# A change to a kernel

A Trainium2 kernel in raw Bass. Each change is traced through the code before it is run; then its result is given, and at the end why.

## The inputs

From the reference program:

~~~python
kernel_name = 'mk_macaron_d2_jaxref_r8_4740b2'
~~~

The reference program's inputs, by name, type and shape:

~~~text
L0_attn_x: float32 [1, 2048, 128]
L0_attn_time_decay: float32 [1, 1, 128]
L0_attn_time_first: float32 [1, 1, 128]
L0_attn_time_mix_k: float32 [1, 1, 128]
L0_attn_time_mix_v: float32 [1, 1, 128]
L0_attn_time_mix_r: float32 [1, 1, 128]
L0_attn_Wk: float32 [128, 128]
L0_attn_Wv: float32 [128, 128]
L0_attn_Wr: float32 [128, 128]
L0_attn_Wo: float32 [128, 128]
L0_ffn_router_w: float32 [128, 8]
L0_ffn_router_b: float32 [8]
L0_ffn_w1: float32 [8, 128, 512]
L0_ffn_b1: float32 [8, 512]
L0_ffn_w2: float32 [8, 512, 128]
L0_ffn_b2: float32 [8, 128]
L1_attn_gamma: float32 [128]
L1_attn_w_qkv: float32 [128, 3072]
L1_attn_w_out: float32 [1024, 128]
L1_ffn_w_gate: int32 [384, 128]
L1_ffn_w_up: int32 [384, 128]
L1_ffn_w_down: int32 [128, 384]
~~~

## The kernel

This version passes the check below. Parts that the changes do not touch are left out, as marked.

~~~python
import concourse.bass as bass
from concourse import mybir
from concourse.alu_op_type import AluOpType as ALU
from contextlib import ExitStack
fp32 = mybir.dt.float32
fp32r = mybir.dt.float32r
int32 = mybir.dt.int32
ACT = mybir.ActivationFunctionType
AX = mybir.AxisListType
ds = bass.ds
C = 128
T = 2048
CH = 512
NC = T // CH
NT = T // 128
TPC = CH // 128
E, H0 = 8, 512
HT0 = H0 // 128
UNITS = E * HT0
HEADS, DH = 16, 64
PAIRS = HEADS // 2
H1 = 384
HT1 = H1 // 128
GROUPS = NT // 2
LN_EPS = 1e-5
RMS_EPS = 1e-12
QUANT_SCALE = 1.0 / 127.0
SCORE_SCALE = DH ** -0.5
NO_STATE = -1e38
EXCLUDE = -3.0e38
LAG = 4
PV_LAG = 3
PRIME = 1
PAIRS_OF_MAXIMA = ((0, 1, 1, 1, 1, 1, 1, 2), (1,) * 8, (1,) * 8, (1,) * 8)
PAIR_AT = ([(it, 0) for it in range(8)] + [(it, 1) for it in range(8)]
           + [(it, half) for it in range(8, NT) for half in range(2)])
MAXIMA = 2 * NT
FIRST_MAXIMA = 8 + TPC
V_STEPS = NT // TPC
V_SPLIT = ((0, 3), (1, 0))
SCALE_GROUP = 3
COPY_GROUP = 2
ACC = GROUPS // 2
PIECES = 4
PIECE = CH // PIECES
MOVES_HI, MOVES_LO = 4, 2
SPARE = (((4, "turn", 1), (5, "sums", 0), (7, "out", 0)),
# ... lines 48 to 50 left out
LOW_QK = {(3, 4): 0, (3, 6): 1}
LATE_LOW = {0: 2, 2: 3}
LATE_QK = 1
LAST_ADD = 7
TURN_END = 5
END_SUMS, END_INVERT, END_SCALE, END_OUT = 4, 5, 6, 7
END_TURN, END_LATE_OUT, END_LATE_ADD = 3, 5, 6
TICKS = 2 * NC * UNITS
TAIL = LAG + 6
HEAD_START = 18
NORMS = ((0, 0), (0, 1), (0, 2), (1, 0), (0, 3), (1, 1), (2, 0), (1, 2), (2, 1), (1, 3), (2, 2), (2, 3))
ROUTE_AT = (-18, 0, 22, 60, 98, 136, 174, 193)
RWKV_AT = (40, 78, 116, 154)
WEIGHTS_AT = (-6, -2, 2, 6, 10, 14, 18, 22)
MOST = 112
WEIGHT_PARTS = ((0, 1), (1, 2), (2, 4), (4, 8))
N_MEAN, N_CEN, N_SQR, N_VAR, N_STD, N_REC, N_SPREAD, N_OUT = 0, 1, 2, 5, 6, 7, 10, 11
R_HIGH, R_LOGITS, R_LOW, R_TOP, R_SECOND, R_EXP, R_GATES, R_TURN, R_ROWS = 12, 13, 13, 14, 15, 16, 17, 20, 21
K_DIFF, K_MIX, K_PROJECT, K_EVICT = 12, (13, 14, 15), (15, 16, 18), (16, 17, 19)
K_MAX, K_F1, K_F2, K_Q, K_E1, K_E2 = 17, 18, 19, 20, 21, 22
K_EXP = (20, 21, 22, 23)
# ... lines 72 to 74 left out
def macaron_kernel(nc, a, out, g_scratch, l_scratch, r_scratch):
    ctx = ExitStack()
    with ctx:
        def sb(name, shape, dt=fp32, where=ctx):
            return where.enter_context(nc.sbuf_tensor(name, shape, dt))
        def sem(name):
            return ctx.enter_context(nc.semaphore(name))
# ... lines 82 to 136 left out
        ka = [sb(f"ka{i}", [128, T], fp32r, two) for i in range(2)]
        kb = [sb(f"kb{i}", [DH + 1, T], fp32r, two) for i in range(2)]
        qa = [sb(f"qa{i}", [128, T], fp32r, two) for i in range(2)]
        qb = [sb(f"qb{i}", [DH + 1, T], fp32r, two) for i in range(2)]
# ... lines 141 to 152 left out
        m_part = sb("m_part", [128, NT, 2], where=two)
        m_col = [sb(f"m_col{i}", [128, NT], where=two) for i in range(2)]
# ... lines 155 to 168 left out
        low_half = p_raw[:, 0:ACC, :, :].rearrange("p g n b -> p (g n b)")
        high_half = p_raw[:, ACC + 1:GROUPS + 1, :, :].rearrange("p g n b -> p (g n b)")
# ... lines 171 to 175 left out
        ps = ctx.enter_context(nc.psum_tensor("ps", [128, 8, CH], fp32))
# ... lines 177 to 207 left out
        qkw_hi, qkw_lo, vw_hi, vw_lo = sem("qkw_hi"), sem("qkw_lo"), sem("vw_hi"), sem("vw_lo")
        v_ps, v_out, v_hi, v_lo = sem("v_ps"), sem("v_out"), sem("v_hi"), sem("v_lo")
        proj_ps, hi_done, lo_done = sem("proj_ps"), sem("hi_done"), sem("lo_done")
        hi_moved = [sem("hi_moved0"), sem("hi_moved1")]
        lo_moved = [[sem(f"lo_moved{i}{j}") for j in range(2)] for i in range(2)]
        m_ready, mt_ps, mt_done, m_loaded = sem("m_ready"), sem("mt_ps"), sem("mt_done"), sem("m_loaded")
        st_ps, raw_done, ph_done, pl_done, pv_done = (
            sem("st_ps"), sem("raw_done"), sem("ph_done"), sem("pl_done"), sem("pv_done"))
        s_ps, s_max = sem("s_ps"), sem("s_max")
# ... lines 217 to 224 left out
        def chunk(c):
            return ds(c * CH, CH)
        def sums_bank(c):
            return 6 + c % 2
        def spare_bank(c):
            return 6 + (c + 1) % 2
        def chunk_of(head, c):
            return NC * head + c
        def before(head, c, by):
            c -= by
            while c < 0:
                head, c = head - 1, c + NC
            return head, c
        def exists(head):
            return not isinstance(head, int) or head >= 0
        def wait_hi_moved(eng, head, par, n):
            eng.wait_ge(hi_moved[par], 16 * MOVES_HI * (2 * (head - par) + n + 1))
        def wait_lo_moved(eng, head, par, n):
            eng.wait_ge(lo_moved[par][n % 2], 16 * MOVES_LO * (head - par + n // 2 + 1))
        def slots(g):
            return p_raw[:, g if g < ACC else g + 1, :, :].rearrange("p n b -> p b n")
        def spare_plan(head, c, par, project, has_next):
            plan = []
            for at, kind, n in SPARE[c]:
                if kind == "v" and not (project and par == 0):
                    continue
                if kind == "qk" and not project:
                    continue
                if kind == "turn" and n == 0 and not has_next:
                    continue
                if kind == "turn" and n == 1 and isinstance(head, int) and head == 0:
                    continue
                if kind == "sums" and not exists(before(head, c, 1)[0]):
                    continue
                if kind == "out" and not exists(before(head, c, 2)[0]):
                    continue
                plan.append((at, kind, n))
            return plan
        def wait_x(eng, k, c):
            if k == 0:
                eng.wait_ge(x_loaded[c], 16)
            elif k == 2:
                eng.wait_ge(rwkv_added, c + 1)
            elif k == 1 or k == 3:
                eng.wait_ge(y_add, E * ((k // 2) * NC + c + 1))
            else:
                eng.wait_ge(x_ready, PRIME + NC * (k - 4) + c + 1)
        def norm_index(k, c):
            return NORMS.index((k, c))
        def earlier_norms(i, rwkv):
            return sum((k == 1) == rwkv for k, _ in NORMS[:i])
        CONST = 3 + E + 2
        L1_CONST = 5
        @block.sync
        def _(sp):
# ... lines 280 to 325 left out
            def maxima_row(head, par, part):
                sp.wait_ge(mt_done, 2 * head + part + 1)
                cols = slice(0, CH) if part == 0 else slice(CH, T)
                sp.dma_start(qb[par][DH:DH + 1, cols].bitcast(fp32), m_t[0:TPC if part == 0 else NT - TPC, :].bitcast(fp32)).then_inc(m_loaded, 16)
            def store_sums(head, c):
                sp.wait_ge(l_done, chunk_of(head, c) + 1)
                sp.dma_start(l_scratch[ds(head, 1), chunk(c)], l_row[:, :]).then_inc(l_stored, 16)
            def load_sums(head, c):
                sp.wait_ge(l_stored, 16 * (chunk_of(head, c) + 1))
                sp.dma_start(l_col[:, c % 2, :], l_scratch[ds(head, 1), chunk(c)].rearrange("a (p t) -> (a p) t", p=128)).then_inc(l_loaded, 16)
# ... lines 336 to 341 left out
            def move_high(head, par, n, hi):
                sp.wait_ge(hi_done, chunk_of(head, n) + 1)
                cols = chunk(n)
                for dst, src in ((qa[par][0:DH, cols], hi[0:DH, :]), (qa[par][DH:128, cols], hi[0:DH, :]),
                                 (ka[par][DH:128, cols], hi[DH:128, :]), (kb[par][0:DH, cols], hi[DH:128, :])):
                    sp.dma_start(dst.bitcast(fp32), src).then_inc(hi_moved[par], 16)
            def move_low(head, par, n, lo):
                sp.wait_ge(lo_done, chunk_of(head, n) + 1)
                cols = chunk(n)
                for dst, src in ((ka[par][0:DH, cols], lo[DH:128, :]), (qb[par][0:DH, cols], lo[0:DH, :])):
                    sp.dma_start(dst.bitcast(fp32), src).then_inc(lo_moved[par][n % 2], 16)
            def load_qk(head):
                for s in range(2):
                    sp.dma_start(qk_raw[:, s, :],
                                  a["w_qkv"][:, ds(head * DH + s * HEADS * DH, DH)]).then_inc(qk_loaded, 16)
            def load_v(pair):
                sp.dma_start(wv_raw[:, :], a["w_qkv"][:, ds(pair * 2 * DH + 2 * HEADS * DH, 2 * DH)]).then_inc(wv_loaded, 16)
            def load_o(head, par):
                for rows in (slice(0, DH), slice(DH, 128)):
                    sp.dma_start(w_o[par][rows, :], a["w_out"][ds(head * DH, DH), :]).then_inc(wo_loaded, 16)
            def window(pair, par, project, late_project, qk_after, v_after):
                head = 2 * pair + par
                last = isinstance(head, int) and head == HEADS - 1
                for c in range(NC):
                    scaled, summed = before(head, c, 2), before(head, c, 1)
                    if c == 0 and late_project:
                        move_high(head + 1, 1 - par, 2, qk_hi)
                        move_low(head + 1, 1 - par, 2, qk_low[0])
                    if exists(scaled[0]) and not (last and c > 0):
                        store_inverse(*scaled)
                        load_inverse(*scaled)
                    if c == 0 and late_project:
                        move_high(head + 1, 1 - par, 3, qk_hi)
                        move_low(head + 1, 1 - par, 3, qk_low[1])
                    if c == 0 and not (isinstance(head, int) and head == 0):
                        maxima_row(head, par, 1)
                    if c == 2 and not last:
                        if qk_after:
                            sp.wait_ge(qkw_lo, head + 3)
                            load_qk(head + 3)
                        if v_after:
                            sp.wait_ge(vw_lo, pair + 2)
                            load_v(pair + 2)
                        if not (isinstance(head, int) and head == 0):
                            sp.wait_ge(out_ps, NC * head)
                        load_o(head + 1, 1 - par)
                    if c == NC - 1 and project:
                        move_high(head + 2, par, 0, qk_hi)
                        move_low(head + 2, par, 0, qk_low[0])
                    if exists(summed[0]) and not last:
                        store_sums(*summed)
                        load_sums(*summed)
                    if c == 1 and not last:
                        maxima_row(head + 1, 1 - par, 0)
                    if c == NC - 1 and project:
                        move_high(head + 2, par, 1, qk_hi)
                        move_low(head + 2, par, 1, qk_low[1])
            load_qk(0)
            load_v(0)
            load_o(0, 0)
            sp.wait_ge(qkw_lo, 1)
            load_qk(1)
            for head in range(2):
                for n in range(NC):
                    at = NC * head + n
                    move_high(head, head, n, low_half[:, chunk(at)])
                    move_low(head, head, n, high_half[:, chunk(at)])
            sp.wait_ge(qkw_lo, 2)
            load_qk(2)
            sp.wait_ge(vw_lo, 1)
            load_v(1)
            maxima_row(0, 0, 0)
            maxima_row(0, 0, 1)
            window(0, 0, True, False, True, False)
            window(0, 1, True, True, True, True)
            for pair in range(1, PAIRS - 2):
# ... lines 418 to 423 left out
            for c in range(NC):
                sp.wait_ge(x_ready, PRIME + NC * 2 + c + 1)
                sp.dma_start(out[:, chunk(c)], x[:, chunk(c)]).then_inc(stored, 16)
            sp.wait_ge(stored, 16 * NC)
# ... lines 428 to 534 left out
            def window(pair, par, project):
                head = 2 * pair + par
                last = isinstance(head, int) and head == HEADS - 1
                for c in range(NC):
                    for g in range(GROUPS):
                        low_part(head, c, g)
                        if g == SCALE_GROUP:
                            scaled = before(head, c, 2)
                            if exists(scaled[0]) and not (last and c > 0):
                                scale(*scaled)
                        if (c, g) == V_SPLIT[par] and (par == 0 or project):
                            low_v(head + 1, 1 - par)
                        if (c, g) == (1, 1) and project:
                            low_qk_weights(par, head + 2)
                            if par == 0:
                                low_v_weights(pair + 1)
            def attention():
                low_qk_weights(0, 0)
                low_v_weights(0)
                low_qk_weights(1, 1)
                low_v(0, 0)
                window(0, 0, True)
                window(0, 1, True)
                for pair in range(1, PAIRS - 1):
                    window(pair, 0, True)
                    window(pair, 1, True)
                window(PAIRS - 1, 0, False)
                window(PAIRS - 1, 1, False)
# ... lines 563 to 566 left out
        def _(pe):
# ... lines 568 to 687 left out
            def quant_ffn(k, before):
# ... lines 689 to 709 left out
                down(NC - 1)
            def project_qk(par, c, bank):
                w_hi_ = qk_h[par][:, :, :].rearrange("p a d -> p (a d)")
                w_lo_ = qk_l[par][:, :, :].rearrange("p a d -> p (a d)")
                split_product(ps[:, bank, :], w_hi_, w_lo_, x_h[:, chunk(c)], x_l[:, chunk(c)], True, True).then_inc(proj_ps, 1)
            def project_v(b, bank):
                for t in range(TPC):
                    tile = slice((TPC * b + t) * 128, (TPC * b + t) * 128 + 128)
                    o = ps[:, bank, t * 128:t * 128 + 128]
                    mm(o, x_h[:, tile], wv_hl[:, 1, :], start=True, stop=False)
                    mm(o, x_h[:, tile], wv_hl[:, 0, :], start=False, stop=False)
                    last = mm(o, x_l[:, tile], wv_hl[:, 0, :], start=False, stop=True)
                last.then_inc(v_ps, 1)
            def score_pair(head, par, q):
                it, half = PAIR_AT[q]
                if q == PAIR_AT.index((0, half)):
                    wait_hi_moved(pe, head, par, 2 * half + 1)
                    for n in (2 * half, 2 * half + 1):
                        wait_lo_moved(pe, head, par, n)
                pe.wait_ge(s_max, PRIME + MAXIMA * head + q)
                for b in range(2):
                    last = mm(ps[:, 4 + b, :], qa[par][:, it * 128:it * 128 + 128], ka[par][:, chunk(2 * half + b)],
                              start=True, stop=True)
                last.then_inc(s_ps, 1)
            def turn_maxima(head, par, part, bank):
                tiles = slice(0, TPC) if part == 0 else slice(TPC, NT)
                pe.wait_ge(m_ready, 2 * head + part + 1)
                mm(ps[0:tiles.stop - tiles.start, bank, 0:128], m_col[par][:, tiles], ident[:, :],
                   start=True, stop=True).then_inc(mt_ps, 1)
            def scores_t(head, par, c, g):
                n = GROUPS * chunk_of(head, c) + g
                if g == 0 and c < 2:
                    pe.wait_ge(m_loaded, 16 * (2 * head + c + 1))
                if not (isinstance(n, int) and n < 2):
                    pe.wait_ge(raw_done, n - 1)
                    pe.wait_ge(ph_done, n - 1)
                for j in range(2):
                    jt = 2 * g + j
                    st = ps[:, 2 * (g % 2) + j, :]
                    mm(st, ka[par][:, jt * 128:jt * 128 + 128], qa[par][:, ds(c * CH, CH)], start=True, stop=False)
                    last = mm(st, kb[par][:, jt * 128:jt * 128 + 128], qb[par][:, ds(c * CH, CH)], start=False, stop=True)
                last.then_inc(st_ps, 1)
            def values(head, par, c, g):
                n = GROUPS * chunk_of(head, c) + g
                if c == 0 and g == 0:
                    pe.wait_ge(v_lo, head + 1)
                pe.wait_ge(ph_done, n + 1)
                pe.wait_ge(pl_done, n + 1)
                bank = sums_bank(c)
                def high(j, start, stop):
                    return mm(ps[:, bank, :], v_hl[:, par, 2 * g + j, :], p_h[:, g % 4, j, :], start=start, stop=stop)
                def low(j):
                    return mm(ps[0:DH, bank, :], v_hl[:, par, 2 * g + j, 0:DH], p_l[:, g % 4, j, :], start=False, stop=False)
                high(0, g == 0, False)
                low(0)
                low(1)
                high(1, False, g == GROUPS - 1).then_inc(pv_done, 1)
# ... lines 767 to 775 left out
            def evicted(head, pair, c, kind, n):
                k = chunk_of(head, c)
                if kind == "turn":
                    pe.wait_ge(mt_done, 2 * (head + 1 - n) + n + 1)
                elif kind == "sums":
                    pe.wait_ge(l_done, k)
                elif kind == "out":
                    pe.wait_ge(out_add, k - 1)
                elif kind == "v":
                    pe.wait_ge(v_out, V_STEPS * (pair + 1) + n + 1)
                elif kind == "qk":
                    pe.wait_ge(hi_done, NC * (head + 2) + n + 1)
                    pe.wait_ge(lo_done, NC * (head + 2) + n + 1)
            def main_chunk(pair, par, c, has_next, project, late_project):
                head = 2 * pair + par
                last = isinstance(head, int) and head == HEADS - 1
                plan = [] if last else spare_plan(head, c, par, project, has_next)
                pairs = iter(range(sum(map(sum, PAIRS_OF_MAXIMA[:c])), MAXIMA))
                for g in range(GROUPS):
                    scores_t(head, par, c, g)
                    maxima = PAIRS_OF_MAXIMA[c][g] if has_next else 0
                    if maxima > 0:
                        score_pair(head + 1, 1 - par, next(pairs))
                    if g == PV_LAG:
                        if c > 0:
                            then = (head, pair, c - 1)
# ... lines 802 to 809 left out
                        if last and c > 0:
                            pe.wait_ge(x_ready, PRIME + NC + c - 1) if c > 1 else pe.wait_ge(out_add, NC * (HEADS - 1))
                    if g >= PV_LAG:
                        values(head, par, c, g - PV_LAG)
                    elif exists(before(head, c, 1)[0]):
                        earlier = before(head, c, 1)
                        values(earlier[0], par if c > 0 else 1 - par, earlier[1], GROUPS - PV_LAG + g)
                    if maxima > 1:
                        score_pair(head + 1, 1 - par, next(pairs))
                    if c == 0 and g == LATE_QK and late_project:
                        spare = spare_bank(NC - 1)
                        evicted(head - 1, pair + par - 1, NC - 1, "qk", 2)
# ... lines 822 to 846 left out
                    if last:
# ... lines 848 to 852 left out
                        if g == END_SUMS:
                            if c == 0:
                                pe.wait_ge(mt_done, 2 * HEADS)
                            else:
                                pe.wait_ge(o_done, chunk_of(head, c))
# ... lines 858 to 864 left out
            def end_out(i, bank):
# ... lines 866 to 868 left out
                mm(ps[:, bank, :], w_o[0 if i == 0 else 1][:, :], o_raw[:, (i + 1) % 2, :], start=True, stop=True).then_inc(end_ps, 1)
            def window(pair, par, has_next, project, late_project):
                for c in range(NC):
                    main_chunk(pair, par, c, has_next, project, late_project)
            def attention():
                pe.wait_ge(xl_done, NC * 4)
                pe.wait_ge(l1_const, L1_CONST)
                for head in range(2):
                    pe.wait_ge(qkw_lo, head + 1)
                    for n in range(NC):
                        project_qk(head, n, NC * head + n)
                pe.wait_ge(vw_lo, 1)
                for b in range(V_STEPS):
                    pe.wait_ge(lo_done, b + 1)
                    pe.wait_ge(hi_done, b + 1)
                    project_v(b, b)
                pe.wait_ge(lo_done, 2 * NC)
                pe.wait_ge(hi_done, 2 * NC)
                wait_hi_moved(pe, 0, 0, NC - 1)
                for n in (NC - 2, NC - 1):
                    wait_lo_moved(pe, 0, 0, n)
                for it in range(NT):
                    if it == 1:
                        pe.wait_ge(v_out, V_STEPS)
                    if it >= 2:
                        pe.wait_ge(s_max, PRIME + 2 * (it - 1))
                    for c in range(NC):
                        last = mm(ps[:, 4 * ((it + 1) % 2) + c, :], qa[0][:, it * 128:it * 128 + 128], ka[0][:, chunk(c)],
                                  start=True, stop=True)
                    last.then_inc(s_ps, 2)
                pe.wait_ge(s_max, PRIME + MAXIMA)
                turn_maxima(0, 0, 0, 4)
                turn_maxima(0, 0, 1, 5)
                pe.wait_ge(mt_done, 2)
                wait_hi_moved(pe, 1, 1, NC - 1)
                for n in (NC - 2, NC - 1):
                    wait_lo_moved(pe, 1, 1, n)
                window(0, 0, True, True, False)
                window(0, 1, True, True, True)
                for pair in range(1, PAIRS - 1):
                    window(pair, 0, True, True, True)
                    window(pair, 1, True, True, True)
                window(PAIRS - 1, 0, True, False, True)
                window(PAIRS - 1, 1, False, False, False)
                for g in range(GROUPS - PV_LAG, GROUPS):
                    values(HEADS - 1, 1, NC - 1, g)
                end_sums(HEADS - 1, NC - 1, 4)
                end_out(NC, 5)
# ... lines 917 to 924 left out
        def _(act):
# ... lines 926 to 1020 left out
            def high_qk_weights(par, head):
                act.wait_ge(qk_loaded, 32 * (head + 1))
                af(qk_h[par][:, :, :], qk_raw[:, :, :], ACT.Copy).then_inc(qkw_hi, 1)
# ... lines 1024 to 1026 left out
            def high_qk(head, par, n, bank, hi, staged):
                at = NC * head + n
                act.wait_ge(proj_ps, at + 1)
                if staged:
                    if n > 0:
                        wait_hi_moved(act, head, par, n - 1)
                    else:
                        wait_hi_moved(act, head - 1, 1 - par, NC - 1)
                af(hi.bitcast(fp32r), ps[:, bank, :], ACT.Copy, scale=qk_scale[:, 0:1]).then_inc(hi_done, 1)
            def copy_v(pair, b, bank):
                act.wait_ge(v_ps, V_STEPS * pair + b + 1)
                if b == 0 and not (isinstance(pair, int) and pair == 0):
                    act.wait_ge(v_lo, 2 * pair)
                af(v_raw[:, TPC * b:TPC * b + TPC, :].rearrange("p t d -> p (t d)"), ps[:, bank, :], ACT.Copy).then_inc(v_out, 1)
            def high_v(pair, head, par):
                act.wait_ge(v_out, V_STEPS * (pair + 1))
                if par == 1 or not (isinstance(head, int) and head == 0):
                    act.wait_ge(pv_done, GROUPS * NC * (head - 1))
                af(v_hl[:, par, :, 0:DH], v_raw[:, :, par * DH:par * DH + DH], ACT.Copy).then_inc(v_hi, 1)
            def turn_maxima(head, part, bank):
                act.wait_ge(mt_ps, 2 * head + part + 1)
                if not (isinstance(head, int) and head == 0 and part == 0):
                    act.wait_ge(m_loaded, 16 * (2 * head + part))
                rows = slice(0, TPC if part == 0 else NT - TPC)
                af(m_t[rows, :], ps[rows, bank, 0:128], ACT.Copy).then_inc(mt_done, 1)
# ... lines 1052 to 1077 left out
            def main_chunk(pair, par, c, has_next, project, late_project):
                head = 2 * pair + par
                last = isinstance(head, int) and head == HEADS - 1
                plan = [] if last else spare_plan(head, c, par, project, has_next)
                summed = before(head, c, 1)
                for g in range(GROUPS):
                    exponentials(head, c, g)
                    if g == COPY_GROUP and exists(summed[0]):
                        copy_out(*summed)
                    if c == 0 and g == LATE_QK and late_project:
                        high_qk(head + 1, 1 - par, NC - 1, spare_bank(NC - 1), qk_hi, True)
                    for at, kind, n in plan:
                        if at != g:
                            continue
                        if kind == "turn":
                            turn_maxima(head + 1 - n, n, spare_bank(c))
                        elif kind == "sums":
                            row_sums(*summed, spare_bank(c))
                        elif kind == "v":
                            copy_v(pair + 1, n, spare_bank(c))
                        elif kind == "qk":
                            high_qk(head + 2, par, n, spare_bank(c), qk_hi, True)
                    if last and (c, g) == (0, END_TURN):
                        turn_maxima(head, 1, spare_bank(c))
                    if (c, g) == V_SPLIT[par] and (par == 0 or project):
                        high_v(pair + par, head + 1, 1 - par)
            def window(pair, par, has_next, project, late_project):
                main_chunk(pair, par, 0, has_next, project, late_project)
                if project:
                    high_qk_weights(par, 2 * pair + par + 2)
                    if par == 0:
                        high_v_weights(pair + 1)
                for c in range(1, NC):
                    main_chunk(pair, par, c, has_next, project, late_project)
            def attention():
                high_parts(3)
                high_qk_weights(0, 0)
                high_v_weights(0)
                high_qk_weights(1, 1)
                for head in range(2):
                    for n in range(NC):
                        high_qk(head, head, n, NC * head + n, low_half[:, chunk(NC * head + n)], False)
                for b in range(V_STEPS):
                    copy_v(0, b, b)
                high_v(0, 0, 0)
                turn_maxima(0, 0, 4)
                turn_maxima(0, 1, 5)
                window(0, 0, True, True, False)
                window(0, 1, True, True, True)
                for pair in range(1, PAIRS - 1):
                    window(pair, 0, True, True, True)
                    window(pair, 1, True, True, True)
                window(PAIRS - 1, 0, True, False, True)
                window(PAIRS - 1, 1, False, False, False)
                copy_out(HEADS - 1, NC - 1)
# ... lines 1133 to 1140 left out
        def _(dve):
# ... lines 1142 to 1180 left out
            def low_parts(j):
                for c in range(NC):
                    dve.wait_ge(xh_done, NC * j + c + 1)
                    tt(x_l[:, chunk(c)], xn[:, chunk(c)], x_h[:, chunk(c)].bitcast(fp32), ALU.subtract).then_inc(xl_done, 1)
# ... lines 1185 to 1332 left out
            def low_qk(head, par, n, bank, hi, lo, staged):
                at = NC * head + n
                dve.wait_ge(hi_done, at + 1)
                if staged:
                    if n > 1:
                        wait_lo_moved(dve, head, par, n - 2)
                    else:
                        wait_lo_moved(dve, head - 1, 1 - par, NC - 2 + n)
                stt(lo.bitcast(fp32r), ps[:, bank, :], qk_scale[:, 0:1], hi, ALU.mult, ALU.subtract).then_inc(lo_done, 1)
            def first_half_sum(head, c, i):
                k = chunk_of(head, c)
                cols = slice(i * PIECE, i * PIECE + PIECE)
                if i == 0:
                    dve.wait_ge(raw_done, GROUPS * k + GROUPS // 2)
                    if not (isinstance(k, int) and k == 0):
                        dve.wait_ge(all_sum, PIECES * k)
                nc.vector.tensor_reduce(p_raw[:, ACC, cols, 0], p_raw[:, 0:ACC, cols, :].rearrange("p g n b -> p n g b"),
                                        AX.XY, ALU.add).then_inc(half_sum, 1)
            def whole_sum(head, c, i):
                k = chunk_of(head, c)
# ... lines 1353 to 1359 left out
                        dve.wait_ge(l_ps, k)
                nc.vector.tensor_reduce(l_sum[:, cols], p_raw[:, ACC:GROUPS + 1, cols, :].rearrange("p g n b -> p n g b"),
                                        AX.XY, ALU.add).then_inc(all_sum, 1)
            def maximum(head, q):
                it, half = PAIR_AT[q]
                dve.wait_ge(s_ps, MAXIMA * head + q + 1)
                nc.vector.tensor_reduce(m_part[:, it, half:half + 1], ps[:, 4:6, :].rearrange("p b n -> p (b n)"),
                                        AX.X, ALU.max).then_inc(s_max, 1)
            def maxima_end(head, par, part):
                tiles = slice(0, TPC) if part == 0 else slice(TPC, NT)
                dve.wait_ge(s_max, PRIME + MAXIMA * head + (FIRST_MAXIMA if part == 0 else MAXIMA))
                nc.vector.tensor_reduce(m_col[par][:, tiles], m_part[:, tiles, :], AX.X, ALU.max, negate=True).then_inc(m_ready, 1)
            def invert(head, c):
                k = chunk_of(head, c)
                dve.wait_ge(l_loaded, 16 * (k + 1))
                if not (isinstance(k, int) and k == 0):
                    dve.wait_ge(o_scaled, k)
                nc.vector.reciprocal(r_col[:, c % 2, :], l_col[:, c % 2, :]).then_inc(r_ready, 1)
            def add_out(head, c, bank):
                dve.wait_ge(out_ps, chunk_of(head, c) + 1)
                stt(x[:, chunk(c)], ps[:, bank, :], 1.0 / C, x[:, chunk(c)], ALU.mult, ALU.add).then_inc(out_add, 1)
            def end_invert(i, bank):
                dve.wait_ge(end_l, i + 1)
                if i == 0:
                    dve.wait_ge(o_scaled, NC * (HEADS - 1) - 1)
                nc.vector.reciprocal(r_bc, ps[:, bank, :]).then_inc(end_r, 1)
            def end_scale(i):
                dve.wait_ge(end_r, i + 1)
                dve.wait_ge(o_done, NC * (HEADS - 1) + i)
                at = o_raw[:, (i + 1) % 2, :]
                tt(at, at, r_bc, ALU.mult).then_inc(end_o, 1)
# ... lines 1391 to 1394 left out
            def main_chunk(pair, par, c, has_next, project, late_project):
                head = 2 * pair + par
                last = isinstance(head, int) and head == HEADS - 1
                summed = before(head, c, 1)
                pairs = iter(range(sum(map(sum, PAIRS_OF_MAXIMA[:c])), MAXIMA))
                for g in range(GROUPS):
                    if g >= GROUPS // 2:
                        first_half_sum(head, c, g - GROUPS // 2)
                    elif exists(summed[0]):
                        whole_sum(*summed, g)
                    if c == 0 and g in LATE_LOW and late_project:
                        low_qk(head + 1, 1 - par, LATE_LOW[g], spare_bank(NC - 1), qk_hi, qk_low[LATE_LOW[g] % 2], True)
                    if (c, g) in LOW_QK and project:
                        low_qk(head + 2, par, LOW_QK[c, g], spare_bank(c), qk_hi, qk_low[LOW_QK[c, g] % 2], True)
                    if g == 0:
                        scaled, added = before(head, c, 2), before(head, c, 3)
                        if c > 0 and exists(added[0]) and not last:
                            add_out(*added, spare_bank(c - 1))
                        if last and c > 0:
                            end_add(c - 1, spare_bank(c - 1))
                        if exists(scaled[0]) and not (last and c > 0):
                            invert(*scaled)
                        if c == 0 and not (isinstance(head, int) and head == 0):
                            maxima_end(head, par, 1)
                    if (c, g) == (1, TURN_END) and has_next:
                        maxima_end(head + 1, 1 - par, 0)
                    if (c, g) == (NC - 1, LAST_ADD) and not last:
                        add_out(head, c - 2, spare_bank(c))
                    if last:
                        if (c, g) == (0, END_LATE_ADD):
                            add_out(HEADS - 2, 2, 4)
                        if g == END_INVERT:
                            end_invert(c, spare_bank(c))
                        if g == END_SCALE:
                            end_scale(c)
                    for _ in range(PAIRS_OF_MAXIMA[c][g] if has_next else 0):
                        maximum(head + 1, next(pairs))
            def window(pair, par, has_next, project, late_project):
                main_chunk(pair, par, 0, has_next, project, late_project)
                for c in range(1, NC):
                    main_chunk(pair, par, c, has_next, project, late_project)
            def attention():
                low_parts(3)
                for head in range(2):
                    for n in range(NC):
                        at = NC * head + n
                        low_qk(head, head, n, at, low_half[:, chunk(at)], high_half[:, chunk(at)], False)
                for it in range(NT):
                    dve.wait_ge(s_ps, 2 * (it + 1))
                    nc.vector.tensor_reduce(m_part[:, it, 0:1], ps[:, 4 * ((it + 1) % 2):4 * ((it + 1) % 2) + 4, :].rearrange("p b n -> p (b n)"),
                                            AX.X, ALU.max).then_inc(s_max, 2)
                dve.wait_ge(s_max, PRIME + MAXIMA)
                ts(m_col[0][:, 0:TPC], m_part[:, 0:TPC, 0], -1.0, None, ALU.mult).then_inc(m_ready, 1)
                ts(m_col[0][:, TPC:NT], m_part[:, TPC:NT, 0], -1.0, None, ALU.mult).then_inc(m_ready, 1)
                window(0, 0, True, True, False)
                window(0, 1, True, True, True)
                for pair in range(1, PAIRS - 1):
                    window(pair, 0, True, True, True)
                    window(pair, 1, True, True, True)
                window(PAIRS - 1, 0, True, False, True)
                window(PAIRS - 1, 1, False, False, False)
                for i in range(PIECES):
                    whole_sum(HEADS - 1, NC - 1, i)
                end_add(NC - 1, spare_bank(NC - 1))
                end_invert(NC, 4)
                end_scale(NC)
                end_add(NC, 5)
            mixtures()
            layer_norm(3)
            dve.wait_ge(l1_loaded, 16 * 3)
            nc.vector.tensor_copy(wgu[:, :, :], wgu_i).then_inc(dequantised, 1)
            nc.vector.tensor_copy(wd[:, :, :], wd_i).then_inc(dequantised, 1)
            step(ts(gamma1[:, :], gamma1[:, :], 1.0, float(C) ** 0.5, ALU.add, ALU.mult))
            quant_ffn(0)
# ... lines 1469 to 1472 left out
def kernel(**inputs):
# ... lines 1474 to 1496 left out
    for name, v in laid.items():
        v = np.ascontiguousarray(v)
        arrays[f"in_{name}"] = v
        aps[name] = nc.dram_tensor(f"in_{name}", v.shape, mybir.dt.from_np(v.dtype), kind="ExternalInput").ap()
    out = nc.dram_tensor("out_xT", (C, T), fp32, kind="ExternalOutput").ap()
    g_scratch = nc.dram_tensor("g_scratch", (2, E, T), fp32, kind="Internal").ap()
    l_scratch = nc.dram_tensor("l_scratch", (HEADS, T), fp32, kind="Internal").ap()
    r_scratch = nc.dram_tensor("r_scratch", (HEADS, T), fp32, kind="Internal").ap()
# ... lines 1505 to 1508 left out
~~~

## The check

Each version is built for the chip and then run in the instruction-level simulator with its race detector on. The run must end, and the outputs must be finite and agree with the reference within bounds. A version can fail by a data race, a semaphore race, a deadlock, NaN or inf, wrong values, a read of memory that it has not written, or a refusal by the build. The simulator fills memory that was never written with NaN and refuses most reads of bytes that still belong to an earlier tile.

## Change 1, to the kernel above

~~~diff
--- before.py
+++ after.py
@@ -35,6 +35,8 @@
 PAIR_AT = ([(it, 0) for it in range(8)] + [(it, 1) for it in range(8)]
            + [(it, half) for it in range(8, NT) for half in range(2)])
 MAXIMA = 2 * NT
+OPENING_MAXIMA = ((3, 3, 3, 3, 3, 3, 2, 0), (1, 1, 2, 1, 1, 2, 1, 2), (1, 1, 2, 1, 1, 2, 1, 2), (1, 1, 2, 1, 1, 2, 1, 1))
+OPENING_END, OPENING_TURN_END, OPENING_TURN = 6, (2, 1), (4, "turn", 0)
 FIRST_MAXIMA = 8 + TPC
 V_STEPS = NT // TPC
 V_SPLIT = ((0, 3), (1, 0))
@@ -245,21 +247,30 @@
             return p_raw[:, g if g < ACC else g + 1, :, :].rearrange("p n b -> p b n")
         def spare_plan(head, c, par, project, has_next):
             plan = []
-            for at, kind, n in SPARE[c]:
+            opening = isinstance(head, int) and head == 0
+            if opening and c == 0:
+                return [(7, "turn", 1)]
+            for at, kind, n in SPARE[c] + ((OPENING_TURN,) if opening and c == 2 else ()):
                 if kind == "v" and not (project and par == 0):
                     continue
                 if kind == "qk" and not project:
                     continue
                 if kind == "turn" and n == 0 and not has_next:
                     continue
-                if kind == "turn" and n == 1 and isinstance(head, int) and head == 0:
+                if kind == "turn" and opening and c != 2:
                     continue
                 if kind == "sums" and not exists(before(head, c, 1)[0]):
                     continue
                 if kind == "out" and not exists(before(head, c, 2)[0]):
                     continue
                 plan.append((at, kind, n))
-            return plan
+            return sorted(plan)
+        def maxima_plan(head, c):
+            if isinstance(head, int) and head == 0:
+                if c == 0:
+                    return 0, OPENING_MAXIMA[0], FIRST_MAXIMA
+                return 1, OPENING_MAXIMA[c], sum(map(sum, OPENING_MAXIMA[1:c]))
+            return head + 1, PAIRS_OF_MAXIMA[c], sum(map(sum, PAIRS_OF_MAXIMA[:c]))
         def wait_x(eng, k, c):
             if k == 0:
                 eng.wait_ge(x_loaded[c], 16)
@@ -373,7 +384,7 @@
                     if c == 0 and late_project:
                         move_high(head + 1, 1 - par, 3, qk_hi)
                         move_low(head + 1, 1 - par, 3, qk_low[1])
-                    if c == 0 and not (isinstance(head, int) and head == 0):
+                    if c == 0:
                         maxima_row(head, par, 1)
                     if c == 2 and not last:
                         if qk_after:
@@ -391,7 +402,7 @@
                     if exists(summed[0]) and not last:
                         store_sums(*summed)
                         load_sums(*summed)
-                    if c == 1 and not last:
+                    if c == (2 if isinstance(head, int) and head == 0 else 1) and not last:
                         maxima_row(head + 1, 1 - par, 0)
                     if c == NC - 1 and project:
                         move_high(head + 2, par, 1, qk_hi)
@@ -411,7 +422,6 @@
             sp.wait_ge(vw_lo, 1)
             load_v(1)
             maxima_row(0, 0, 0)
-            maxima_row(0, 0, 1)
             window(0, 0, True, False, True, False)
             window(0, 1, True, True, True, True)
             for pair in range(1, PAIRS - 2):
@@ -720,15 +730,16 @@
                     mm(o, x_h[:, tile], wv_hl[:, 0, :], start=False, stop=False)
                     last = mm(o, x_l[:, tile], wv_hl[:, 0, :], start=False, stop=True)
                 last.then_inc(v_ps, 1)
-            def score_pair(head, par, q):
+            def score_pair(head, par, q, first_bank=4):
                 it, half = PAIR_AT[q]
                 if q == PAIR_AT.index((0, half)):
                     wait_hi_moved(pe, head, par, 2 * half + 1)
                     for n in (2 * half, 2 * half + 1):
                         wait_lo_moved(pe, head, par, n)
-                pe.wait_ge(s_max, PRIME + MAXIMA * head + q)
+                free = q if head > 0 or q >= FIRST_MAXIMA else max(q - 1, 0)
+                pe.wait_ge(s_max, PRIME + MAXIMA * head + free)
                 for b in range(2):
-                    last = mm(ps[:, 4 + b, :], qa[par][:, it * 128:it * 128 + 128], ka[par][:, chunk(2 * half + b)],
+                    last = mm(ps[:, first_bank + b, :], qa[par][:, it * 128:it * 128 + 128], ka[par][:, chunk(2 * half + b)],
                               start=True, stop=True)
                 last.then_inc(s_ps, 1)
             def turn_maxima(head, par, part, bank):
@@ -790,12 +801,13 @@
                 head = 2 * pair + par
                 last = isinstance(head, int) and head == HEADS - 1
                 plan = [] if last else spare_plan(head, c, par, project, has_next)
-                pairs = iter(range(sum(map(sum, PAIRS_OF_MAXIMA[:c])), MAXIMA))
+                of, counts, start = maxima_plan(head, c)
+                pairs = iter(range(start, MAXIMA))
                 for g in range(GROUPS):
                     scores_t(head, par, c, g)
-                    maxima = PAIRS_OF_MAXIMA[c][g] if has_next else 0
+                    maxima = counts[g] if has_next else 0
                     if maxima > 0:
-                        score_pair(head + 1, 1 - par, next(pairs))
+                        score_pair(of, of % 2, next(pairs))
                     if g == PV_LAG:
                         if c > 0:
                             then = (head, pair, c - 1)
@@ -814,8 +826,8 @@
                     elif exists(before(head, c, 1)[0]):
                         earlier = before(head, c, 1)
                         values(earlier[0], par if c > 0 else 1 - par, earlier[1], GROUPS - PV_LAG + g)
-                    if maxima > 1:
-                        score_pair(head + 1, 1 - par, next(pairs))
+                    for _ in range(1, maxima):
+                        score_pair(of, of % 2, next(pairs))
                     if c == 0 and g == LATE_QK and late_project:
                         spare = spare_bank(NC - 1)
                         evicted(head - 1, pair + par - 1, NC - 1, "qk", 2)
@@ -873,33 +885,29 @@
             def attention():
                 pe.wait_ge(xl_done, NC * 4)
                 pe.wait_ge(l1_const, L1_CONST)
-                for head in range(2):
-                    pe.wait_ge(qkw_lo, head + 1)
-                    for n in range(NC):
-                        project_qk(head, n, NC * head + n)
-                pe.wait_ge(vw_lo, 1)
-                for b in range(V_STEPS):
-                    pe.wait_ge(lo_done, b + 1)
-                    pe.wait_ge(hi_done, b + 1)
-                    project_v(b, b)
-                pe.wait_ge(lo_done, 2 * NC)
-                pe.wait_ge(hi_done, 2 * NC)
-                wait_hi_moved(pe, 0, 0, NC - 1)
-                for n in (NC - 2, NC - 1):
-                    wait_lo_moved(pe, 0, 0, n)
-                for it in range(NT):
-                    if it == 1:
-                        pe.wait_ge(v_out, V_STEPS)
-                    if it >= 2:
-                        pe.wait_ge(s_max, PRIME + 2 * (it - 1))
-                    for c in range(NC):
-                        last = mm(ps[:, 4 * ((it + 1) % 2) + c, :], qa[0][:, it * 128:it * 128 + 128], ka[0][:, chunk(c)],
-                                  start=True, stop=True)
-                    last.then_inc(s_ps, 2)
-                pe.wait_ge(s_max, PRIME + MAXIMA)
-                turn_maxima(0, 0, 0, 4)
-                turn_maxima(0, 0, 1, 5)
-                pe.wait_ge(mt_done, 2)
+                pe.wait_ge(qkw_lo, 1)
+                for n in range(NC):
+                    project_qk(0, n, n)
+                for q in range(FIRST_MAXIMA):
+                    score_pair(0, 0, q, 4 + 2 * (q % 2))
+                    if 1 <= q <= NC:
+                        n = q - 1
+                        if n == 0:
+                            pe.wait_ge(qkw_lo, 2)
+                        pe.wait_ge(lo_done, n + 1)
+                        pe.wait_ge(hi_done, n + 1)
+                        project_qk(1, n, n)
+                    elif NC < q <= 2 * NC:
+                        b = q - NC - 1
+                        if b == 0:
+                            pe.wait_ge(vw_lo, 1)
+                        pe.wait_ge(lo_done, NC + b + 1)
+                        pe.wait_ge(hi_done, NC + b + 1)
+                        project_v(b, b)
+                pe.wait_ge(s_max, PRIME + FIRST_MAXIMA)
+                turn_maxima(0, 0, 0, 6)
+                pe.wait_ge(mt_done, 1)
+                pe.wait_ge(v_out, V_STEPS)
                 wait_hi_moved(pe, 1, 1, NC - 1)
                 for n in (NC - 2, NC - 1):
                     wait_lo_moved(pe, 1, 1, n)
@@ -1116,12 +1124,15 @@
                 high_qk_weights(1, 1)
                 for head in range(2):
                     for n in range(NC):
-                        high_qk(head, head, n, NC * head + n, low_half[:, chunk(NC * head + n)], False)
+                        high_qk(head, head, n, n, low_half[:, chunk(NC * head + n)], False)
                 for b in range(V_STEPS):
                     copy_v(0, b, b)
                 high_v(0, 0, 0)
-                turn_maxima(0, 0, 4)
-                turn_maxima(0, 1, 5)
+                turn_maxima(0, 0, 6)
+                for par in range(2):
+                    wait_hi_moved(act, par, par, NC - 1)
+                    for n in (NC - 2, NC - 1):
+                        wait_lo_moved(act, par, par, n)
                 window(0, 0, True, True, False)
                 window(0, 1, True, True, True)
                 for pair in range(1, PAIRS - 1):
@@ -1360,10 +1371,10 @@
                         dve.wait_ge(l_ps, k)
                 nc.vector.tensor_reduce(l_sum[:, cols], p_raw[:, ACC:GROUPS + 1, cols, :].rearrange("p g n b -> p n g b"),
                                         AX.XY, ALU.add).then_inc(all_sum, 1)
-            def maximum(head, q):
+            def maximum(head, q, first_bank=4):
                 it, half = PAIR_AT[q]
                 dve.wait_ge(s_ps, MAXIMA * head + q + 1)
-                nc.vector.tensor_reduce(m_part[:, it, half:half + 1], ps[:, 4:6, :].rearrange("p b n -> p (b n)"),
+                nc.vector.tensor_reduce(m_part[:, it, half:half + 1], ps[:, first_bank:first_bank + 2, :].rearrange("p b n -> p (b n)"),
                                         AX.X, ALU.max).then_inc(s_max, 1)
             def maxima_end(head, par, part):
                 tiles = slice(0, TPC) if part == 0 else slice(TPC, NT)
@@ -1396,7 +1407,9 @@
                 head = 2 * pair + par
                 last = isinstance(head, int) and head == HEADS - 1
                 summed = before(head, c, 1)
-                pairs = iter(range(sum(map(sum, PAIRS_OF_MAXIMA[:c])), MAXIMA))
+                of, counts, start = maxima_plan(head, c)
+                pairs = iter(range(start, MAXIMA))
+                opening = isinstance(head, int) and head == 0
                 for g in range(GROUPS):
                     if g >= GROUPS // 2:
                         first_half_sum(head, c, g - GROUPS // 2)
@@ -1416,7 +1429,7 @@
                             invert(*scaled)
                         if c == 0 and not (isinstance(head, int) and head == 0):
                             maxima_end(head, par, 1)
-                    if (c, g) == (1, TURN_END) and has_next:
+                    if (c, g) == (OPENING_TURN_END if opening else (1, TURN_END)) and has_next:
                         maxima_end(head + 1, 1 - par, 0)
                     if (c, g) == (NC - 1, LAST_ADD) and not last:
                         add_out(head, c - 2, spare_bank(c))
@@ -1427,25 +1440,24 @@
                             end_invert(c, spare_bank(c))
                         if g == END_SCALE:
                             end_scale(c)
-                    for _ in range(PAIRS_OF_MAXIMA[c][g] if has_next else 0):
-                        maximum(head + 1, next(pairs))
+                    for _ in range(counts[g] if has_next else 0):
+                        maximum(of, next(pairs))
+                    if opening and (c, g) == (0, OPENING_END):
+                        maxima_end(0, 0, 1)
             def window(pair, par, has_next, project, late_project):
                 main_chunk(pair, par, 0, has_next, project, late_project)
                 for c in range(1, NC):
                     main_chunk(pair, par, c, has_next, project, late_project)
             def attention():
                 low_parts(3)
-                for head in range(2):
-                    for n in range(NC):
-                        at = NC * head + n
-                        low_qk(head, head, n, at, low_half[:, chunk(at)], high_half[:, chunk(at)], False)
-                for it in range(NT):
-                    dve.wait_ge(s_ps, 2 * (it + 1))
-                    nc.vector.tensor_reduce(m_part[:, it, 0:1], ps[:, 4 * ((it + 1) % 2):4 * ((it + 1) % 2) + 4, :].rearrange("p b n -> p (b n)"),
-                                            AX.X, ALU.max).then_inc(s_max, 2)
-                dve.wait_ge(s_max, PRIME + MAXIMA)
-                ts(m_col[0][:, 0:TPC], m_part[:, 0:TPC, 0], -1.0, None, ALU.mult).then_inc(m_ready, 1)
-                ts(m_col[0][:, TPC:NT], m_part[:, TPC:NT, 0], -1.0, None, ALU.mult).then_inc(m_ready, 1)
+                for n in range(NC):
+                    low_qk(0, 0, n, n, low_half[:, chunk(n)], high_half[:, chunk(n)], False)
+                for q in range(FIRST_MAXIMA):
+                    maximum(0, q, 4 + 2 * (q % 2))
+                    if 1 <= q <= NC:
+                        n = q - 1
+                        low_qk(1, 1, n, n, low_half[:, chunk(NC + n)], high_half[:, chunk(NC + n)], False)
+                maxima_end(0, 0, 0)
                 window(0, 0, True, True, False)
                 window(0, 1, True, True, True)
                 for pair in range(1, PAIRS - 1):
~~~

### Trace

1. Hunks in order.
 - Constants: OPENING_MAXIMA, OPENING_END, OPENING_TURN_END, OPENING_TURN.
 - spare_plan: head 0 gets a turn of part 1 at (0,7) and of head 1 part 0 at (2,4); plans are sorted. maxima_plan is new.
 - SP: row part 1 of head 0 moves into the window; row part 0 of head 1 moves to c = 2.
 - score_pair: bank argument and `free` threshold on s_max. PE main_chunk takes counts from the plan.
 - PE prologue: head 0 projected to banks 0-3, then 12 half-row score pairs in banks 4-5 / 6-7, interleaved with project_qk(1) and project_v in banks 0-3.
 - ACT: high_qk banks become n, turn into bank 6, waits on hi_moved and lo_moved before the window.
 - DVE: maximum by bank, maxima_end for head 0, low_qk of head 1 interleaved.

2. Counts. OPENING_MAXIMA[0] sums to 3*6+2+0 = 20, and FIRST_MAXIMA = 12, so 12+20 = 32 = MAXIMA. Rows 1, 2, 3 sum to 11, 11, 10 = 32. `start` is 12 for c = 0, then 0, 11, 22. The old increments of 2 for 16 trips gave 32 on s_ps and s_max; 32 increments of 1 give the same. Head 1 continues from 32 correctly.

3. Are tiles 0-3 complete after 12 pairs? PAIR_AT[0..7] is (0..7, 0) and [8..11] is (0..3, 1). Yes; maxima_end(0,0,0) waits for `PRIME + MAXIMA * head + FIRST_MAXIMA`. Part 1 follows at (0,6), after all 20 remaining maxima. For head 1, at (2,1) there are 11+1 = 12 maxima issued, which meets that wait.

4. PSUM reuse among scores. q = 0 uses banks 4-5, q = 1 uses 6-7, q = 2 uses 4-5 and waits for s_max >= PRIME+1, so maximum 0 has read 4-5. q = 11 waits for PRIME+10, so maximum 9 is finished with 6-7. q = 12, in bank 4, waits for PRIME+12. The turn in bank 6 waits for PRIME+12 as well. No collision.

5. Banks 0-3. project_qk(1,0,0) waits for lo_done 1 and hi_done 1, so ACT and DVE have both read bank 0. project_v(0,0) waits for 5 and 5. The window's scores_t in banks 0-3 follow `pe.wait_ge(v_out, V_STEPS)`. These are closed.

6. Is there a cycle? PE at q = 1 needs lo_done 1; DVE issues all four low_qk of head 0 before its first maximum. At q = 5 PE needs lo_done 5, which DVE reaches after maximum 1, from s_ps 2. ACT runs high_qk of head 1 after proj_ps 5..8, issued at q = 1..4. SP moves head 0 first, without needing head 1. The chain advances.

7. Turns and rows. Turn part 1 of head 0 needs m_ready 2, which DVE gives at (0,6); PE has issued its last score at g = 6. SP `maxima_row(head, par, 1)` at c = 0 waits for mt_done 2, and scores_t at c = 1 waits for m_loaded 32. Chunk 0 reads columns 0..511 only, written by part 0. m_t is rewritten for part 1 after m_loaded 16, and for head 1 part 0 after 32. The remaining SPARE rows are left out; nothing rests on them. The PE call for kind "turn" is also left out.

8. p_raw, which holds low_half and high_half, is rewritten in the window. The new ACT waits for hi_moved at NC-1 and both lo_moved parities, for both heads, require totals: 16*4*4 = 256 and 16*2*2 = 64. Every move DMA has landed by then.

9. Now the loads of qa and ka before the first score. At q = 0, `wait_hi_moved(pe, head, par, 2 * half + 1)` is hi_moved[0] >= 16*4*2 = 128. The lo waits are lo_moved[0][0] >= 32 and lo_moved[0][1] >= 32. The removed prologue instead waited for NC-1, that is 256 and 64, the total of everything ever issued by then.

10. Can chunk 2's moves supply counts toward 128? SP issues move_high(0,0,n) once `sp.wait_ge(hi_done, chunk_of(head, n) + 1)` passes. ACT's high_qk for head 0 has staged False, so `wait_hi_moved(act, head, par, n - 1)` is skipped. PE issues all four project_qk(0,...) before q = 0. hi_done can therefore reach 3 and then 4 with no landing of chunk 1 required; move_low likewise waits only for lo_done. SP never waits for hi_moved between these. So chunks 0..3, 16 high DMAs worth 256, may be in flight together on hi_moved[0].

11. A schedule: chunk 0 gives 64, three DMAs of chunk 1 give 48, and the first DMA of chunk 2 gives 16. The sum is 128 with the fourth DMA of chunk 1 not landed. The Trainium skill, in "DMA: Bandwidth & Descriptors", states that completion is not FIFO per issuing engine and that two in-flight DMAs sharing a semaphore let a wait pass before the earlier one has landed. Nothing printed excludes this order.

12. Does lo_moved rescue it? Chunks 0 and 2 share lo_moved[0][0] (32 each, wait at 32); chunks 1 and 3 share lo_moved[0][1]. These DMAs too are unstaged, so 32 on parity 0 may include chunk 2's increments. The lo counts say nothing certain about the high moves. It has the same fault rather than a cure.

13. Does the same shape occur in the steady windows? There high_qk is staged: chunk n's production waits for hi_moved of n-1, and low_qk waits for n-2 of the same parity, so a later chunk's increments come only after the earlier ones landed. For head 1, score_pair(1,1,0) follows PE's wait for NC-1, all 256. Only head 0's q = 0 is exposed; q = 8 (half 1) waits for 256 and is sound, though its position is too late for q = 0..7.

14. What depends on it: q = 0 reads qa[0][:, 0:128] over 128 partitions and ka[0] chunks 0 and 1, whose rows DH..127 come from move_high and rows 0..DH-1 of ka from move_low. A premature pass would also be a data race. The ambiguous increment is the condition of the wait itself.

15. Weighing. Banks, counts and turn order hold. The fault is the partial-total wait at q = 0 on hi_moved[0] and on both lo_moved semaphores, with later chunks' DMAs unordered against it. It should be met first as a semaphore race; the consequent read race on qa/ka ranks second. The forecast is a failure by semaphore race.

Verdict before the run: it fails with a semaphore race (chance of passing: 7 in 100).

### Result

The version failed with a semaphore race.

~~~text
SemaphoreRace: PE (I-6745) waits for semaphore $201 hi_moved0 >= 128, which can be met by SP (I-239) (incremented it to 16), SP (I-240) (incremented it to 32), SP (I-241) (incremented it to 48), SP (I-242) (incremented it to 64), SP (I-247) (incremented it to 80), SP (I-248) (incremented it to 96), SP (I-249) (incremented it to 112), SP (I-250) (incremented it to 128) and also by SP (I-241) (incremented it to 48), SP (I-242) (incremented it to 64), SP (I-247) (incremented it to 80), SP (I-248) (incremented it to 96), SP (I-249) (incremented it to 112), SP (I-250) (incremented it to 128), SP (I-255) (incremented it to 144), SP (I-256) (incremented it to 160): on hardware the wait may pass after either.
~~~

## Trying a fix

Step 10 found it: SP's unstaged moves of head 0 may all be in flight. The message's I-239 to I-250 make 128 on hi_moved0, and so do I-241 to I-256. PE needs the totals before q = 0: 256, and 64 on each lo_moved semaphore, which step 12 shows equally exposed.

~~~diff
--- before.py
+++ after.py
@@ -889,4 +889,7 @@
                 for n in range(NC):
                     project_qk(0, n, n)
+                wait_hi_moved(pe, 0, 0, NC - 1)
+                for n in (NC - 2, NC - 1):
+                    wait_lo_moved(pe, 0, 0, n)
                 for q in range(FIRST_MAXIMA):
                     score_pair(0, 0, q, 4 + 2 * (q % 2))
~~~

The totals 256, 64 and 64 can be met only by all of head 0's moves; head 2's moves depend on later PE projections. The smaller waits in score_pair then hold already, as they do for head 1. No cycle arises: the four projections precede the waits, and DVE issues head 0's low_qk before any maximum. The remaining risk is a fault this one hid, likely in the left-out eviction or turn lines of the opening window. Chance of passing: 79 in 100.

The patched version passed the check.

The pass confirms that the total waits remove the reported fault, on `hi_moved[0]`; it was not run on a chip. "PE needs the totals before q = 0" holds only while the chunks share these semaphores: q = 0 to 7 read only chunks 0 and 1 of `qa[0]` and `ka[0]`. The patch orders more than needed, giving up overlap of those scores with the moves of chunks 2 and 3.

## Why change 1 failed

The deciding rule is that a wait must not be one that different increments can meet. Its ground is on the skill page on DMA: completion is not FIFO per issuing engine, and DMAs in flight sharing a semaphore can let a wait for part of their total pass early. Before the change, PE's prologue waited for `NC - 1` ahead of every score, the total then issued. With the change, a chip could read stale `qa` or `ka`; it was not run on one.

The trace in hindsight. The forecast of a semaphore race was right. Steps 9 to 11 decided it: a threshold of 128 against a possible 256, with nothing holding chunk 2 back. Step 11's example misses one DMA of chunk 1, while the message's alternative misses two early DMAs and takes two later ones; both are the same defect. Step 12's doubt about `lo_moved` rests on the code, 32 awaited and 64 possible per parity, since the message names only `hi_moved0`. The patched version met neither that fault nor the read race of step 14. Its run reported no fault in the banks, counts and turns of steps 2 to 8, in the simulator only.

To carry over. When a change moves a consumer ahead so that it waits for part of a DMA semaphore's total, check whether later DMAs on that semaphore can already be in flight; if they can, give the part its own semaphore, have the consumer wait for the total, or order the later DMAs after the earlier ones have landed or after the consumer's wait.
